# A change to a kernel

A Trainium2 kernel in raw Bass. Each change is traced through the code before it is run; then its result is given, and at the end why.

## The inputs

From the reference program:

~~~python
kernel_name = 'mk_seq_preln_d1_jaxref_r2_e58ca8'
~~~

The reference program's inputs, by name, type and shape:

~~~text
L0_attn_x: float32 [16, 1024, 512]
L0_attn_A_log: float32 [512, 16]
L0_attn_D: float32 [512]
L0_attn_x_proj_w: float32 [96, 512]
L0_attn_dt_proj_w: float32 [512, 64]
L0_attn_dt_proj_b: float32 [512]
L0_ffn_attention_mask: float32 [4, 1, 2048, 2048]
L0_ffn_position_ids: int32 [4, 2048]
L0_ffn_router_w: float32 [512, 1]
L0_ffn_router_b: float32 [1]
L0_ffn_wq: float32 [512, 512]
L0_ffn_wk: float32 [512, 512]
L0_ffn_wv: float32 [512, 512]
L0_ffn_wo: float32 [512, 512]
L0_ffn_w1: float32 [512, 2048]
L0_ffn_w2: float32 [2048, 512]
L0_ffn_ln1: float32 [512]
L0_ffn_ln2: float32 [512]
~~~

## The kernel

This version passes the check below. Parts that the changes do not touch are left out, as marked.

~~~python
from contextlib import ExitStack
import numpy as np
import concourse.bass as bass
from concourse import mybir
ALU = mybir.AluOpType
ACT = mybir.ActivationFunctionType
F32 = mybir.dt.float32
BF16 = mybir.dt.bfloat16
I32 = mybir.dt.int32
U32 = mybir.dt.uint32
AX = mybir.AxisListType
P = 128
EPS = 1e-5
B, L, D, N, R = 16, 1024, 512, 16, 64
CH = 32
NT = P // CH
CHUNKS = D // CH
GROUPS = N // NT
TILES = CHUNKS * GROUPS
TC = L // P
KD = D // P
HALF = 512
# ... lines 23 to 54 left out
LN2 = 7
# ... lines 56 to 59 left out
def psum_places():
    freed, user, place, before = [0, 1, 2], {2: (0, 0, "dx")}, {(0, 0, "dx"): 2}, {}
    for b in range(4):
        par = b % 2
        for c in range(CHUNKS):
            for use in (0, 1, 2, 3, "dx"):
# ... lines 66 to 71 left out
                assert place.setdefault(key, spot) == spot
                if spot in user:
                    was = user[spot]
                    before[key] = (was[0] - at[0], *was[1:])
                user[spot] = at
    return place, before
PLACE, BEFORE = psum_places()
# ... lines 79 to 85 stand in the diff
        def ps(name, shape, dt=F32):
# ... lines 87 to 93 stand in the diff
        nsum = sb("nsum", [P, CH])
        xproj = sb("xproj", [P, KD, R + 2 * N])
        dtw = sb("dtw", [R, D])
        dtb = sb("dtb", [P, KD])
        dcol = sb("dcol", [P, KD])
        dskip = sb("dskip", [P, KD, P])
        a_neg = sb("a_neg", [P, CHUNKS * GROUPS])
        rw = sb("rw", [P, D])
        rb = sb("rb", [P, 1])
        xr = sb("xr", [P, 2, TC, D])
        xh = sb("xh", [P, 2, D])
        xhT = sb("xhT", [P, 3, 2, L])
        xpT = sb("xpT", [P, L])
        te = sb("te", [P, L])
        tu = sb("tu", [P, L])
        delT = sb("delT", [P, KD, L])
        dxT = sb("dxT", [P, KD, L])
        bmat = sb("bmat", [P, GROUPS, L])
# ... lines 112 to 118 stand in the diff
        r2 = sb("r2", [P, 9, TC])
        m1 = sb("m1", [P, 3, TC])
        m2 = sb("m2", [P, 3, TC])
        inp = sb("inp", [P, GROUPS, L])
        hid = sb("hid", [P, GROUPS, L])
        ch = sb("ch", [P, GROUPS, L])
        ysb = sb("ysb", [P, 2 * P])
        delr = sb("delr", [P, 2, L])
        dxr = sb("dxr", [P, 2, L])
        consts_in = sem("consts_in")
# ... lines 129 to 135 stand in the diff
        del_rep = [sem("del_rep_even"), sem("del_rep_odd")]
        dx_rep = [sem("dx_rep_even"), sem("dx_rep_odd")]
        repeating = sem("repeating")
        refining = sem("refining")
# ... lines 140 to 144 left out
        hid_ready = sem("hid_ready")
# ... lines 146 to 149 left out
        y_added = sem("y_added")
# ... lines 151 to 156 left out
        ln1 = sem("ln1")
        ln1_act = sem("ln1_act")
        ln2 = sem("ln2")
        ln2_act = sem("ln2_act")
        xh_ready = sem("xh_ready")
        eps_ready = sem("eps_ready")
        dx_made = [sem(f"dx_made_{k}") for k in range(KD)]
        pool_input = sem("pool_input")
        dskip_ready = sem("dskip_ready")
# ... lines 166 to 173 stand in the diff
        def inputs(b, c, g):
            return b * (TILES - len(OWN_AT)) + c * GROUPS + g - sum(p < c for p in OWN_AT)
        def pool_inputs(b, c):
# ... lines 177 to 179 left out
        def batches(body):
            for b in range(nb_run):
                body(b, b % 2)
        def is_last(b):
            return isinstance(b, int) and b == nb_run - 1
        block = ctx.enter_context(nc.Block())
        @block.sync
        def _(sp):
            HT = TC // 2
            def load_x(b, par, h):
                if has(b, 2):
                    sp.wait_ge(out_done[h], b * 16 - 16)
# ... lines 192 to 194 left out
            def store_x1(b, par):
                sp.wait_ge(y_added, b * CHUNKS + CHUNKS)
                sp.dma_start(x1_dram[b].rearrange("(t p) d -> p t d", p=P), xr[:, par]).then_inc(x1_out, 16)
            def store_out(b, par, h):
                sp.wait_ge(out_made, b * TC + (h + 1) * HT)
                sp.dma_start(out[b].rearrange("(t p) d -> p t d", p=P)[:, h * HT:(h + 1) * HT],
                             xr[:, par, h * HT:(h + 1) * HT]).then_inc(out_done[h], 16)
            def repeat(b, c):
                k, r = c // NT, CH * (c % NT)
                if r == 0:
                    sp.wait_ge(dx_made[k], b + 1)
                    sp.sem_inc(repeating, 1)
                if has(b, 1) or c >= 2:
                    sp.wait_ge(dx_ready, b * CHUNKS + c - 1)
                    if c >= 2 and c - 2 in OWN_AT:
                        sp.sem_inc(repeating, 1)
                        sp.wait_ge(pool_input, pool_inputs(b, c - 2))
                    elif c < 2 and c - 2 + CHUNKS in OWN_AT:
                        sp.sem_inc(repeating, 1)
                        sp.wait_ge(pool_input, pool_inputs(b - 1, c - 2 + CHUNKS))
                for n in range(NT):
                    sp.dma_start(dxr[n * CH:(n + 1) * CH, c % 2], dxT[r:r + CH, k]).then_inc(dx_rep[c % 2], 16)
                if has(b, 1) or c >= 2:
                    sp.wait_ge(decay_ready, tile(b, c - 1, 0))
                for n in range(NT):
                    sp.dma_start(delr[n * CH:(n + 1) * CH, c % 2], delT[r:r + CH, k]).then_inc(del_rep[c % 2], 16)
            def store_bc(b):
                sp.wait_ge(aux_emptied, b * NUSE + TC + 2)
                sp.sem_inc(repeating, 1)
                if has(b, 1):
                    for s in b_in + c_in:
                        sp.wait_ge(s, b * 16 * NT)
                sp.dma_start(bc_dram, xpT[R:R + 2 * N]).then_inc(bc_out, 16)
            def spread(b, g, which):
                if g == 0 and which == 0:
                    sp.wait_ge(bc_out, b * 16 + 16)
                    sp.sem_inc(repeating, 1)
                if has(b, 1):
                    if which == 0 and g == OWN and CHUNKS - 1 in OWN_AT:
                        sp.wait_ge(pool_input, pool_inputs(b - 1, CHUNKS - 1))
                    elif which == 0:
                        sp.wait_ge(inp_ready, inputs(b - 1, CHUNKS - 1, g) + 1)
                    else:
                        sp.wait_ge(ch_ready, tile(b - 1, CHUNKS - 1, g) + 1)
# ... lines 239 to 245 left out
            for dst, src in ((ident[:], ident_c), (nsum[:], nsum_c), (xproj[:], w_xproj), (dtw[:], w_dt),
                             (dtb[:], dt_b), (dcol[:], D_col), (a_neg[:], A_log), (rw[:], router_w),
                             (rb[:], router_b)):
                sp.dma_start(dst, src).then_inc(consts_in, 16)
# ... lines 250 to 256 left out
            def body(b, par):
                final = is_last(b)
                for c in range(CHUNKS):
# ... lines 260 to 264 left out
                    elif not final:
# ... lines 266 to 277 left out
                    if c == CHUNKS - 2:
                        for g in range(GROUPS):
                            spread(b + 1, g, 0)
                    if c == CHUNKS - 1:
                        for g in range(2, GROUPS):
# ... lines 283 to 294 stand in the diff
        def _(pe):
            def aux_free(b, key):
                u = USE[key]
                if has(b, 1) or u > 0:
                    pe.wait_ge(aux_emptied, b * NUSE + u)
            def turn_xhat(b, t):
                aux_free(b, ("xhat", t))
                pe.wait_ge(xh_ready, b * TC + t + 1)
                for k in range(KD):
                    last = pe.transpose(aux[:, k * P:(k + 1) * P], xh[:, t % 2, k * P:(k + 1) * P], ident[:])
                last.then_inc(aux_full, 1)
            def project(b, par, h, ks=range(KD)):
                if 0 in ks:
                    aux_free(b, ("proj", h))
                for k in ks:
                    last = pe.matmul(aux[0:R + 2 * N, :], xproj[:, k, :],
                                     xhT[:, xhat_slot(k, par)[0], xhat_slot(k, par)[1], h * HALF:(h + 1) * HALF],
# ... lines 312 to 330 left out
            def sum_states(b, par, c, g):
                if g == 0 and (has(b, 1) or c > 0):
                    pe.wait_ge(y_added, b * CHUNKS + c)
# ... lines 334 to 390 left out
                                if PROJECT[h][k] == (c, g):
                                    project(b + 1, 1 - par, h, (k,))
            batches(body)
# ... lines 394 to 400 stand in the diff
                act.wait_ge(aux_full, b * NUSE + USE[key] + 1)
            def normalise(b, par, t):
                if t == 0:
                    act.wait_ge(ln1, b * LN1 + LN1)
                if t >= 2:
                    act.wait_ge(aux_full, b * NUSE + t - 1)
                elif has(b, 1):
                    act.wait_ge(aux_full, b * NUSE - NUSE + TC - 1 + t)
                nc.scalar.activation(xh[:, t % 2, :], xr[:, par, t, :], ACT.Identity, scale=r1[:, 4, t:t + 1],
# ... lines 410 to 427 left out
            def z_half(b, k, h):
# ... lines 429 to 438 left out
                nc.scalar.activation(te[:, half], aux[:], ACT.Abs, bias=dtb[:, k:k + 1]).then_inc(z_act, 1)
                nc.scalar.activation(dxT[:, k, half], aux[:], ACT.Relu, bias=dtb[:, k:k + 1])\
                    .then_inc(aux_emptied, 1)
            def exp_log(b, k, parts=(0, 1, 2)):
                n = b * KD * ZACT + k * ZACT
                if 0 in parts:
                    act.wait_ge(z_act, n + 2)
                    nc.scalar.activation(te[:], te[:], ACT.Exp, scale=-1.0).then_inc(z_act, 1)
                if 1 in parts:
# ... lines 448 to 450 left out
                    nc.scalar.activation(tu[:], te[:], ACT.Identity, bias=1.0).then_inc(z_act, 1)
                    nc.scalar.activation(delT[:, k, :], te[:], ACT.Ln, bias=1.0).then_inc(z_act, 1)
# ... lines 453 to 455 left out
            def copy_step(b, k, h):
                aux_filled(b, ("s", k, h))
                nc.scalar.activation(delT[:, k, h * HALF:(h + 1) * HALF], aux[:], ACT.Copy).then_inc(aux_emptied, 1)
# ... lines 459 to 472 stand in the diff
                        nc.scalar.activation(m[:, 1, :], m[:, 0, :], ACT.Copy, scale=-1.0 / D).then_inc(chain_act, 1)
                    else:
                        t = i - 9
                        nc.scalar.activation(squares[:, norm, i % 2], xr[:, par, t, :], ACT.Square,
                                             bias=m[:, 1, t:t + 1], accum_out=m[:, 2, t:t + 1])\
                            .then_inc(chain_act, 1)
            def ln1_sums(b, par, steps):
                if 0 in steps:
                    for h in range(2):
                        act.wait_ge(x_in[par][h], (b - par) * 8 + 16)
                    if has(b, 1):
                        act.wait_ge(ln1, b * LN1)
                sums(b, par, steps, 0, m1, ln1_act)
                if 16 in steps:
                    rstd(b, ln1_act, r1, m1)
            def ln2_sums(b, par, steps):
                if 0 in steps:
                    act.wait_ge(y_added, b * CHUNKS + CHUNKS)
# ... lines 491 to 497 stand in the diff
                n = b * LN_ACT + 17
                act.wait_ge(chain_act, n)
                nc.scalar.activation(r[:, 0, :], m[:, 2, :], ACT.Identity, scale=1.0 / D, bias=eps[:])\
                    .then_inc(chain_act, 1)
                act.wait_ge(chain_act, n + 1)
                nc.scalar.activation(r[:, 1, :], r[:, 0, :], ACT.Ln).then_inc(chain_act, 1)
                act.wait_ge(chain_act, n + 2)
                nc.scalar.activation(r[:, 2, :], r[:, 1, :], ACT.Exp, scale=-0.5).then_inc(chain_act, 1)
            def make_out(b, par, t):
                if t % 4 == 0:
                    act.wait_ge(ln2, b * LN2 + LN2 - 1)
                    act.wait_ge(router_sum, b * TC + t + 4)
                    act.wait_ge(x1_out, b * 16 + 16)
                nc.scalar.activation(xr[:, par, t, :], xr[:, par, t, :], ACT.Identity, scale=r2[:, 7, t:t + 1],
                                     bias=r2[:, 6, t:t + 1]).then_inc(out_made, 1)
            def place_free(b, par, c, use):
# ... lines 514 to 516 left out
                if was == "dx":
                    act.wait_ge(inp_ready, inputs(b + back, was_c, 0) + GROUPS - (was_c in OWN_AT))
                else:
                    act.wait_ge(hid_ready, tile(b + back, was_c, was) + 1)
# ... lines 521 to 527 left out
            def copy_dx(b, par, c):
                act.wait_ge(dx_rep[c % 2], (b * (CHUNKS // 2) + c // 2 + 1) * 16 * NT)
                place_free(b, par, c, "dx")
                nc.scalar.activation(place[:, PLACE[par, c, "dx"], :], dxr[:, c % 2, :], ACT.Copy).then_inc(dx_ready, 1)
            def copy_y(b, c):
                act.wait_ge(ch_summed, tile(b, c, GROUPS - 1) + 1)
# ... lines 534 to 536 left out
            def copy_x1(b, par, c):
# ... lines 538 to 540 left out
                nc.scalar.activation(xr[:, par, :, c * CH:(c + 1) * CH].rearrange("p (q t) d -> p t q d", t=2),
                                     ps_y[:, 2 * P:4 * P].rearrange("p (t q d) -> p t q d", t=2, q=4),
                                     ACT.Copy).then_inc(y_added, 1)
# ... lines 544 to 638 left out
        def _(dve):
            def make_input(b, par, c, g):
# ... lines 641 to 644 left out
                if has(b, 1) or c > 0:
                    dve.wait_ge(hid_ready, tile(b, c, g) - GROUPS + 1)
                nc.vector.tensor_tensor(inp[:, g, :], place[:, PLACE[par, c, "dx"], :], bmat[:, g, :], ALU.mult).then_inc(inp_ready, 1)
            def scan(b, par, c, g):
# ... lines 649 to 653 left out
                if has(b, 1) or c > 0:
                    dve.wait_ge(ch_ready, tile(b, c, g) - GROUPS + 1)
                nc.vector.tensor_tensor_scan(hid[:, g, :], place[:, PLACE[par, c, g], :], inp[:, g, :],
                                             0.0, ALU.mult, ALU.add).then_inc(hid_ready, 1)
            def router(b, par, h):
                if h == 0:
# ... lines 660 to 662 left out
                    dve.wait_ge(ln2_act, b * LN_ACT + 9)
# ... lines 664 to 671 left out
            for k in range(KD):
                nc.vector.tensor_scalar(dskip[:, k, :], ident[:], dcol[:, k:k + 1], None, ALU.mult)\
                    .then_inc(dskip_ready, 1)
            for g in range(GROUPS):
                make_input(0, 0, 0, g)
            def body(b, par):
                final = is_last(b)
                other = 1 - par
                for c in range(CHUNKS):
                    for g in range(GROUPS):
# ... lines 682 to 684 left out
                    for g in range(GROUPS):
                        if g == OWN and (c + 1) % CHUNKS in OWN_AT:
                            continue
                        if c < CHUNKS - 1:
                            make_input(b, par, c + 1, g)
# ... lines 690 to 700 stand in the diff
                pool.wait_ge(chain_act, b * LN_ACT + LN_ACT)
                n = b * per
                nc.gpsimd.tensor_tensor(r[:, 3, :], r[:, 2, :], r[:, 2, :], ALU.mult).then_inc(chain, 1)
# ... lines 704 to 706 left out
                pool.sem_inc(refining, 1)
                nc.gpsimd.tensor_scalar(r[:, 3, :], r[:, 5, :], -0.5, 1.5, ALU.mult, ALU.add).then_inc(chain, 1)
# ... lines 709 to 712 left out
            def ln1_finish(b):
                if has(b, 1):
                    pool.wait_ge(xh_ready, b * TC)
                newton(b, m1, r1, ln1, ln1_act, LN1)
            def ln2_finish(b):
# ... lines 718 to 720 left out
                pool.sem_inc(refining, 1)
                nc.gpsimd.tensor_scalar(r2[:, 7, :], r2[:, 4, :], 1.0, None, ALU.add).then_inc(ln2, 1)
            def route(b):
                pool.wait_ge(router_sum, b * TC + TC)
                nc.gpsimd.tensor_tensor(r2[:, 3, :], r2[:, 8, :], r2[:, 4, :], ALU.mult).then_inc(ln2, 1)
                pool.wait_ge(ln2, b * LN2 + LN2)
                pool.sem_inc(refining, 1)
                nc.gpsimd.tensor_tensor(wcol[:, bass.ds(b * TC, TC)], r2[:, 3, :], rb[:].to_broadcast([P, TC]),
                                        ALU.add).then_inc(wcol_ready, 1)
            def make_input(b, c):
                pool.wait_ge(dx_rep[c % 2], (b * (CHUNKS // 2) + c // 2 + 1) * 16 * NT)
                pool.wait_ge(hid_ready, tile(b, c, 0))
                nc.gpsimd.tensor_tensor(inp[:, OWN, :], dxr[:, c % 2, :], bmat[:, OWN, :], ALU.mult)\
                    .then_inc(pool_input, 1)
            def delta(b, par, k, step):
                n = b * 2 * 3 + k * 3
                if step == 0:
                    pool.wait_ge(z_act, b * KD * ZACT + k * ZACT + ZACT)
                    nc.gpsimd.tensor_tensor(tu[:], tu[:], te[:], ALU.add).then_inc(delta_step, 1)
                elif step == 1:
                    pool.wait_ge(delta_step, n + 1)
                    nc.gpsimd.tensor_tensor(delT[:, k, :], delT[:, k, :], tu[:], ALU.add).then_inc(delta_step, 1)
# ... lines 743 to 755 left out
            def body(b, par):
                final = is_last(b)
                for c in range(CHUNKS):
                    for g in range(GROUPS):
                        pool.wait_ge(hid_ready, tile(b, c, g) + 1)
                        if c == 0:
                            pool.wait_ge(c_in[g], (b + 1) * 16 * NT)
                        if has(b, 1) or c > 0:
                            pool.wait_ge(ch_summed, tile(b, c, g) - GROUPS + 1)
                        nc.gpsimd.tensor_tensor(ch[:, g, :], hid[:, g, :], cmat[:, g, :],
                                                ALU.mult).then_inc(ch_ready, 1)
                        if (c, g) in DELTA:
# ... lines 768 to 770 left out
                            elif not final:
# ... lines 772 to 781 left out
            for k, steps in ((0, 4), (1, 3)):
                for step in range(steps):
                    delta(0, 0, k, step)
# ... lines 785 to 791 stand in the diff
BM, SM = 4, 2048
LOWEST = -3.0e38
MAGIC = 12582912.0
# ... lines 795 to 798 left out
BANK_USES = {
    "t0": ["up0", "up2", "gT0", "gT2", "hnT", "v"],
    "t1": ["h2T", "up1", "up3", "gT1", "gT3"],
    "m0": ["q", "qT", "mask", "o"],
    "m1": ["k", "kT", "down", "attn"],
# ... lines 804 to 806 left out
def use_number(i, use):
    bank = BANK_OF[use]
    uses = BANK_USES[bank]
    ahead = len(AHEAD) if bank == "t0" else 0
    if isinstance(i, int) and i == -1:
        return AHEAD.index(use)
    if isinstance(i, int) and i == 0:
        return ahead + [u for u in uses if u not in MLP].index(use)
    skipped = sum(u in MLP for u in uses)
# ... lines 816 to 830 stand in the diff
        batch = sb("batch", [B, 3])
        inv = sb("inv", [P, HD // 2])
        w_qkv = sb("w_qkv", [P, 3, KD, D])
# ... lines 834 to 838 left out
        top = sb("top", [B, K])
        topi = sb("topi", [B, K], U32)
        rows_f = sb("rows_f", [B, 5, K])
# ... lines 842 to 844 left out
        idx_bc = sb("idx_bc", [P, B, K])
# ... lines 846 to 864 left out
        msel = sb("msel", [P, K])
        prob = sb("prob", [P, H, K])
# ... lines 867 to 874 left out
        wts = act_up[0:B].rearrange("p (e t) -> p e t", e=2)
# ... lines 876 to 878 left out
        sq2 = sb("sq2", [P, D], BF16)
        st = sb("st", [P, 6])
        v1 = sb("v1", [P, 2, 24])
# ... lines 882 to 888 stand in the diff
        cols_done = sem("cols_done")
        idxbc_full = sem("idxbc_full")
        pos_first = sem("pos_first")
        pos_in = sem("pos_in")
        angle = sem("angle")
        full = {b: sem(f"full_{b}") for b in banks}
        free = {b: sem(f"free_{b}") for b in banks}
# ... lines 896 to 899 left out
        norm = sem("norm")
# ... lines 901 to 915 left out
        def steps(eng, body):
# ... lines 917 to 934 left out
        def filled(eng, i, use):
            eng.wait_ge(full[BANK_OF[use]], use_number(i, use) + 1)
            return BANK_OF[use]
# ... lines 938 to 944 stand in the diff
                             (inv[:], inv_c)):
                sp.dma_start(dst, src).then_inc(setup_in, 16)
            for dst, src in ((w_qkv[:, 0], wq), (w_qkv[:, 1], wk), (w_qkv[:, 2], wv), (g1[:], ln1), (w_o[:], wo),
                             (g2[:], ln2), (w_1[:], w1), (w_2[:], w2)):
                sp.dma_start(dst, src).then_inc(loaded, 16)
        @block.gpsimd
        def _(pool):
            def take_index(a, dst, j):
                nc.gpsimd.tensor_copy(dst, cols_i[:, j, bass.ds(a, 1)]).then_inc(idx_copied, 1)
            def gather_x(a, par):
# ... lines 955 to 959 left out
                pool.sem_inc(gathering, 1)
                pool.indirect_dma_start(
                    out=xg[:, par, :], out_offset=None, in_=x1_dram,
                    in_offset=bass.IndirectOffsetOnAxis(ap=idx_x[:, par], axis=0)).then_inc(x_in[par], 16)
            def gather_mask(a, par):
# ... lines 965 to 968 left out
                pool.wait_ge(idx_copied, copied_before(a, "mask") + 1)
                pool.sem_inc(gathering, 1)
# ... lines 971 to 973 left out
            def scatter(m, pm):
# ... lines 975 to 977 left out
                pool.sem_inc(scattering, 1)
# ... lines 979 to 982 left out
            def copied_before(a, which):
# ... lines 984 to 988 left out
                at = ("x", "mask").index(which)
# ... lines 990 to 994 left out
            def body(i, par):
                if not (isinstance(i, int) and i >= B - 1):
                    gather_x(i + 1, 1 - par)
# ... lines 998 to 1004 stand in the diff
                    in_offset=bass.IndirectOffsetOnAxis(ap=cols_i[:, 1, b:b + 1], axis=0),
                ).then_inc(arrived, 16)
            gather_x(0, 0)
# ... lines 1008 to 1011 left out
            steps(pool, body)
        @block.tensor
        def _(pe):
            pe.wait_ge(setup_in, 16 * SETUP_DMAS)
            pe.wait_ge(topk, TOPK)
            for j in range(4):
                last = pe.transpose(one["t0"][:, j * B:(j + 1) * B], rows_f[:, j, :], ident[0:B, 0:B])
            last = pe.transpose(one["t0"][:, 4 * B:5 * B], top[:], ident[0:B, 0:B])
            last.then_inc(cols_full, 1)
            for b in range(B):
                last = pe.matmul(banks["s"][:, b // 4, (b % 4) * K:(b % 4 + 1) * K], sel16[:, b, :],
# ... lines 1023 to 1032 left out
            def turn_hn(i):
                pe.wait_ge(norm, (i + 1) * NORM + NORM)
                fill(pe, i, "hnT")
                turn("t0", hn)
            def values(i, ks=range(KD)):
                if 0 in ks:
                    pe.wait_ge(free["t0"], use_number(i, "hnT") + 1)
# ... lines 1040 to 1042 left out
                if KD - 1 in ks:
                    last.then_inc(full["t0"], 1)
            def down(i, j):
# ... lines 1046 to 1048 left out
                if j == 3:
                    last.then_inc(full["m1"], 1)
            pe.wait_ge(folded, FOLDED)
            pe.wait_ge(cols_done, 5)
            turn_hn(-1)
            pe.wait_ge(free["t0"], use_number(-1, "hnT") + 1)
            def body(i, par):
# ... lines 1056 to 1060 left out
                if not mlp(i):
                    values(-1)
                    pe.wait_ge(cols_done, 6)
# ... lines 1064 to 1074 left out
                if mlp(i):
                    pe.wait_ge(free["t1"], use_number(i, "h2T") + 1)
# ... lines 1077 to 1079 left out
                if attention(i):
# ... lines 1081 to 1090 left out
                    last.then_inc(full["m0"], 1)
                    pe.wait_ge(free["m0"], use_number(i, "qT") + 1)
                    pe.wait_ge(free["m1"], use_number(i, "kT") + 1)
# ... lines 1094 to 1120 left out
                if attention(i):
                    pe.wait_ge(free["s"], use_number(i, "aT") + 1)
                    pe.wait_ge(free["t0"], use_number(i - 1, "v") + 1)
# ... lines 1124 to 1131 left out
                    last.then_inc(full["m0"], 1)
                    if not final(i):
                        values(i)
                    pe.wait_ge(free["m0"], use_number(i, "o") + 1)
# ... lines 1136 to 1139 left out
        def _(act):
# ... lines 1141 to 1151 left out
            def inverse_root(chain, n, chain_act, na, var, spare, root):
                act.wait_ge(chain, n)
                nc.scalar.activation(spare, var, ACT.Ln).then_inc(chain_act, 1)
                act.wait_ge(chain_act, na + 1)
                nc.scalar.activation(root, spare, ACT.Exp, scale=-0.5).then_inc(chain_act, 1)
            def prepare(a, par):
                v = v1[:, par, :]
                inverse_root(norm, a * NORM + 8, norm_act, a * 5, v[:, 0:1], v[:, 7:8], v[:, 2:3])
                act.wait_ge(norm, a * NORM + 13)
# ... lines 1161 to 1166 left out
            def copy_ahead(i, par):
                if not (isinstance(i, int) and i == -1):
                    act.wait_ge(full["m1"], use_number(i, "k") + 1)
                copy(i, "hnT", hnT[:])
            def copy_v(i, par):
                if not (isinstance(i, int) and i <= 0):
                    act.wait_ge(full["m0"], use_number(i - 1, "o") + 1)
                copy(i, "v", vsb[:, par, :])
            def sine_and_cosine(first, last, steps):
                act.wait_ge(angle, steps)
# ... lines 1177 to 1218 left out
            steps(act, body)
        @block.vector
        def _(dve):
            V = nc.vector
            chain = [0]
            def link(ins):
# ... lines 1225 to 1237 stand in the diff
                link(V.tensor_scalar(rows_f[:, j, :], rows_f[:, 4, :], scale, batch[:, j:j + 1], ALU.mult, ALU.add))
            link(V.tensor_scalar(rows_f[:, 3, :], top[:], top[:, K - 1:K], None, ALU.is_le))
            assert chain[0] == TOPK
            dve.wait_ge(cols_full, 1)
            t0 = one["t0"]
            for j in range(3):
                V.tensor_copy(cols_i[:, j, :], t0[:, j * B:(j + 1) * B]).then_inc(cols_done, 1)
            V.tensor_copy(notsel[:], t0[:, 3 * B:4 * B]).then_inc(cols_done, 1)
            V.tensor_copy(wsel[:], t0[:, 4 * B:5 * B]).then_inc(cols_done, 1)
            def newton(sem_, at, r0, v, t, u, r):
# ... lines 1248 to 1251 left out
                V.tensor_scalar(t, u, -0.5, 1.5, ALU.mult, ALU.add).then_inc(sem_, 1)
# ... lines 1253 to 1257 left out
            def statistics(a, par):
# ... lines 1259 to 1261 left out
                if not (isinstance(a, int) and a == 0):
                    dve.wait_ge(full["t0"], use_number(a - 2, "hnT") + 1)
                if not (isinstance(a, int) and a <= 1):
                    dve.wait_ge(norm2, (a - 2) * NORM2 + 1)
                V.bn_stats(st[:], xg[:, par, :]).then_inc(norm, 1)
                dve.wait_ge(norm, at + 1)
                V.tensor_tensor(c(3), st[:, 1:2], st[:, 4:5], ALU.add).then_inc(norm, 1)
                V.tensor_tensor(c(4), st[:, 1:2], st[:, 4:5], ALU.subtract).then_inc(norm, 1)
                V.tensor_tensor(c(5), st[:, 2:3], st[:, 5:6], ALU.add).then_inc(norm, 1)
                dve.wait_ge(norm, at + 4)
                V.tensor_scalar(c(1), c(3), 0.5, None, ALU.mult).then_inc(norm, 1)
                V.tensor_tensor(c(6), c(4), c(4), ALU.mult).then_inc(norm, 1)
                V.tensor_scalar(c(5), c(5), 1.0 / D, EPS, ALU.mult, ALU.add).then_inc(norm, 1)
                dve.wait_ge(norm, at + 7)
                V.scalar_tensor_tensor(c(0), c(6), 0.25, c(5), ALU.mult, ALU.add).then_inc(norm, 1)
            def centre(a, par):
# ... lines 1278 to 1281 left out
                V.tensor_scalar(xn[:, par, :], xg[:, par, :], c(1), c(6), ALU.subtract, ALU.mult).then_inc(norm, 1)
            def mean_square(a, par):
                dve.wait_ge(norm_act, a * 5 + 3)
                V.tensor_scalar(column(par, 9), column(par, 8), 1.0 / D, 1e-6, ALU.mult, ALU.add).then_inc(norm, 1)
            def scale_rows(a, par):
# ... lines 1287 to 1289 left out
                dve.wait_ge(norm, at + 14)
                newton(norm, at + 14, c(11), c(9), c(12), c(13), c(14))
                V.tensor_scalar(hn[:], xn[:, par, :], c(14), None, ALU.mult).then_inc(norm, 1)
            def make_base(a, par):
                if not (isinstance(a, int) and a <= 1):
                    dve.wait_ge(row_ready, a - 1)
                V.scalar_tensor_tensor(base[:, par, :], xn[:, par, :], notsel[:, bass.ds(a, 1)], xg[:, par, :],
                                       ALU.mult, ALU.add).then_inc(based, 1)
            dve.wait_ge(cols_done, 5)
# ... lines 1299 to 1325 left out
            V.tensor_copy(idx_bc[:].rearrange("p b k -> p (b k)"),
                          banks["s"][:].rearrange("p j k -> p (j k)")).then_inc(cols_done, 1)
            dve.wait_ge(cols_done, 6)
            dve.wait_ge(angle, ANGLE + 2)
            def one_hot(a):
                if not (isinstance(a, int) and a == 0):
                    dve.wait_ge(full["m0"], use_number(a - 1, "mask") + 1)
# ... lines 1333 to 1335 left out
            def rotate(i, j):
# ... lines 1337 to 1344 left out
                if not (isinstance(i, int) and i == 0):
                    dve.wait_ge(full[("m0", "m1")[j]], use_number(i - 1, ("qT", "kT")[j]) + 1)
# ... lines 1347 to 1354 left out
                V.tensor_tensor(y[:, :, 1, :], y[:, :, 1, :], r[:, :, 1, :], ALU.add).then_inc(rope, 1)
            def body(i, par):
# ... lines 1357 to 1359 left out
                if attention(i):
                    for j, use in enumerate(("q", "k")):
                        rotate(i, j)
                        dve.wait_ge(rope, i * ROPE + 6 * j + 4)
                        dve.sem_inc(free[BANK_OF[use]], 1)
                    one_hot(a)
                    bank = filled(dve, i, "GT")
                    V.tensor_scalar(GT[:], banks["s"][:, 0:2, :].rearrange("p j (k t) -> p (j k) t", t=P),
                                    LOWEST, None, ALU.max).then_inc(free[bank], 1)
# ... lines 1369 to 1376 left out
                    V.tensor_copy(msel[:], one[bank][:, 0:K]).then_inc(free[bank], 1)
                    filled(dve, i, "scores")
                    dve.wait_ge(free[bank], use_number(i, "mask") + 1)
# ... lines 1380 to 1388 left out
                    V.tensor_reduce(mx[:, 0, :], p3, AX.X, ALU.max).then_inc(soft, 1)
# ... lines 1390 to 1396 left out
                    V.tensor_reduce(mx[:, 1, :], p3, AX.X, ALU.add).then_inc(soft, 1)
# ... lines 1398 to 1410 left out
                if mlp(i):
                    bank = filled(dve, i, "down")
                    V.tensor_tensor(x1f[:, pm, :], one[bank], x1f[:, pm, :], ALU.add).then_inc(free[bank], 1)
# ... lines 1414 to 1417 left out
                    V.scalar_tensor_tensor(row[:, pm, :], x1f[:, pm, :], wsel[:, bass.ds(m, 1)], base[:, pm, :],
                                           ALU.mult, ALU.add).then_inc(row_ready, 1)
                if attention(i):
# ... lines 1421 to 1425 left out
                    V.tensor_tensor(x1f[:, par, :], one[bank], xn[:, par, :], ALU.add).then_inc(norm2, 1)
                    dve.wait_ge(norm2, n2 + 1)
                    dve.sem_inc(free[bank], 1)
                    dve.wait_ge(norm2_act, a * 3 + 1)
                    V.tensor_scalar(v[:, 17:18], v[:, 16:17], 1.0 / D, 1e-6, ALU.mult, ALU.add).then_inc(norm2, 1)
                    dve.wait_ge(norm2_act, a * 3 + 3)
                    newton(norm2, n2 + 2, v[:, 19:20], v[:, 17:18], v[:, 20:21], v[:, 21:22], v[:, 22:23])
                    V.tensor_scalar(h2[:, par, :], x1f[:, par, :], v[:, 22:23], None, ALU.mult).then_inc(norm2, 1)
            steps(dve, body)
NORM = 19
# ... lines 1436 to 1450 stand in the diff
    m = np.arange(P)
    batch_rows = np.zeros((B, B, P), np.float32)
    batch_rows[np.arange(B), np.arange(B)] = 1
    b = np.arange(B)
    bm = np.minimum(b, BM - 1)
    inv = 1.0 / np.float32(10000.0) ** (np.arange(0, HD, 2, dtype=np.float32) / np.float32(HD))
    return {
        "ident": np.eye(P, dtype=np.float32),
        "state_sum": (m[:, None] % CH == np.arange(CH)[None]).astype(np.float32),
        "batch_rows": batch_rows,
        "token": (m[:, None] + P * np.arange(TC)[None]).astype(np.float32),
        "batch_first": np.stack([b * L, bm * SM, bm * SM * (SM // L)], 1).astype(np.float32),
        "inv_freq": np.broadcast_to(inv.astype(np.float32), (P, HD // 2)),
    }
def kernel(**inputs):
# ... lines 1466 to 1472 left out
    arrays = {
# ... lines 1474 to 1479 left out
        "router_w": np.broadcast_to(i["L0_ffn_router_w"].reshape(1, D), (P, D)),
        "router_b": np.broadcast_to(i["L0_ffn_router_b"].reshape(1, 1), (P, 1)),
        "mask": i["L0_ffn_attention_mask"].reshape(-1, L),
        "pos": i["L0_ffn_position_ids"].reshape(-1, 1),
        "ln1": i["L0_ffn_ln1"].reshape(KD, P).T,
        "ln2": i["L0_ffn_ln2"].reshape(KD, P).T,
    }
    for name in ("wq", "wk", "wv", "wo", "w1", "w2"):
        arrays[name] = rows(i[f"L0_ffn_{name}"])
    arrays.update(shape_constants(np))
    arrays = {k: np.ascontiguousarray(v) for k, v in arrays.items()}
    nc = bacc.Bacc("TRN2", target_bir_lowering=False, num_devices=1, dynamic_dma_scratch_size=8192)
    a = {k: nc.dram_tensor(f"in_{k}", v.shape, mybir.dt.from_np(v.dtype), kind="ExternalInput").ap()
# ... lines 1493 to 1500 stand in the diff
~~~

## The check

Each version is built for the chip and then run in the instruction-level simulator with its race detector on. The run must end, and the outputs must be finite and agree with the reference within bounds. A version can fail by a data race, a semaphore race, a deadlock, NaN or inf, wrong values, a read of memory that it has not written, or a refusal by the build. The simulator fills memory that was never written with NaN and refuses most reads of bytes that still belong to an earlier tile.

## Change 1, to the kernel above

~~~diff
--- before.py
+++ after.py
@@ -79,7 +79,7 @@
 def xhat_slot(k, par):
     return (0, k) if k < 2 else (1 + par, k - 2)
 def scan_phase(nc, semaphores, x, A_log, w_xproj, w_dt, dt_b, D_col, router_w, router_b, ident_c, nsum_c, bc_dram,
-               x1_dram, w_dram, out, nb_run=B):
+               x1_dram, out, place, nb_run=B):
     with ExitStack() as ctx:
         def sb(name, shape, dt=F32):
             return ctx.enter_context(nc.sbuf_tensor(name, shape, dt))
@@ -87,7 +87,6 @@
             return ctx.enter_context(nc.psum_tensor(name, shape, dt))
         def sem(name):
             return semaphores.enter_context(nc.semaphore(name))
-        place = ps("place", [P, 3, L])
         ps_y = ps("ps_y", [P, HALF])
         aux = ps("aux", [P, HALF])
         ident = sb("ident", [P, P])
@@ -112,7 +111,6 @@
         cmat = sb("cmat", [P, GROUPS, L])
         junk = sb("junk", [P, D], BF16)
         wcol = sb("wcol", [P, B * TC])
-        wrow = te[:, 0:P]
         eps = sb("eps", [P, 1])
         squares = sb("squares", [P, 2, 2, D], BF16)
         r1 = sb("r1", [P, 9, TC])
@@ -129,7 +127,6 @@
         x_in = [[sem(f"x_in_{p}{h}") for h in "ab"] for p in ("even", "odd")]
         x1_out = sem("x1_out")
         out_done = [sem("out_done_a"), sem("out_done_b")]
-        w_out = sem("w_out")
         bc_out = sem("bc_out")
         b_in = [sem(f"b_in_{g}") for g in range(GROUPS)]
         c_in = [sem(f"c_in_{g}") for g in range(GROUPS)]
@@ -166,8 +163,8 @@
         router_sum = sem("router_sum")
         wcol_ready = sem("wcol_ready")
         out_made = sem("out_made")
+        last_summed = sem("last_summed")
         wt_ready = sem("wt_ready")
-        wrow_ready = sem("wrow_ready")
         NCONST = 9
         def tile(b, c, g):
             return b * TILES + c * GROUPS + g
@@ -283,12 +280,8 @@
                             spread(b + 1, g, 1)
             batches(body)
             store_x1(nb_run - 1, 1)
-            sp.wait_ge(wrow_ready, 1)
-            sp.dma_start(w_dram.rearrange("b (t p) -> (b t) p", p=P)[0:nb_run * TC], wrow[0:nb_run * TC])\
-                .then_inc(w_out, 16)
             for h in range(2):
                 store_out(nb_run - 1, 1, h)
-            sp.wait_ge(w_out, 16)
             sp.wait_ge(bc_out, 16 * nb_run)
             sp.wait_ge(x1_out, 16 * nb_run)
         @block.tensor
@@ -394,7 +387,11 @@
             turn_y(nb_run - 1, 1, CHUNKS - 1)
             pe.wait_ge(wcol_ready, nb_run)
             pe.wait_ge(aux_emptied, nb_run * NUSE)
-            pe.transpose(aux[0:nb_run * TC, 0:P], wcol[:, 0:nb_run * TC], ident[:]).then_inc(wt_ready, 1)
+            pe.wait_ge(hid_ready, tile(nb_run - 1, CHUNKS - 1, GROUPS - 1) + 1)
+            for t in range(TC):
+                last = pe.transpose(place[0:nb_run, 0, t * P:(t + 1) * P],
+                                    wcol[:].rearrange("p (b t) -> p t b", t=TC)[:, t], ident[:])
+            last.then_inc(wt_ready, 1)
         @block.scalar
         def _(act):
             def aux_filled(b, key):
@@ -459,14 +456,18 @@
             def copy_rw(b, emptied):
                 act.wait_ge(aux_emptied, emptied)
                 nc.scalar.activation(aux[:], rw[:], ACT.Copy).then_inc(rw_ready, 1)
-            def sums(b, par, steps, norm, m, chain_act):
+            def sums(b, par, steps, norm, m, chain_act, shared=()):
                 n = b * LN_ACT
                 for i in steps:
                     if i in (8, 9):
                         act.wait_ge(chain_act, n + i)
                     elif has(b, 1) or i >= 2:
                         act.wait_ge(chain_act, n + max(i - 1, 0))
-                    if i < 8:
+                    if i == 8 and norm == 1 and is_last(b):
+                        act.wait_ge(last_summed, 1)
+                    if i in shared:
+                        act.sem_inc(chain_act, 1)
+                    elif i < 8:
                         nc.scalar.activation(squares[:, norm, i % 2], xr[:, par, i, :], ACT.Identity,
                                              accum_out=m[:, 0, i:i + 1]).then_inc(chain_act, 1)
                     elif i == 8:
@@ -491,7 +492,7 @@
                     if has(b, 1):
                         act.wait_ge(ln2, b * LN2)
                         act.wait_ge(router_sum, b * TC)
-                sums(b, par, steps, 1, m2, ln2_act)
+                sums(b, par, steps, 1, m2, ln2_act, range(4, 8) if is_last(b) else ())
                 if 16 in steps:
                     rstd(b, ln2_act, r2, m2)
             def rstd(b, chain_act, r, m):
@@ -690,11 +691,12 @@
                         elif not final:
                             make_input(b + 1, other, 0, g)
             batches(body)
+            dve.wait_ge(y_added, nb_run * CHUNKS)
+            dve.wait_ge(ln2, (nb_run - 1) * LN2)
+            nc.vector.tensor_reduce(m2[:, 0, 4:8], xr[:, 1, 4:8, :], AX.X, ALU.add).then_inc(last_summed, 1)
             last = nb_run - 1
             for h in range(2):
                 router(last, 1, h)
-            dve.wait_ge(wt_ready, 1)
-            nc.vector.tensor_copy(wrow[0:nb_run * TC], aux[0:nb_run * TC, 0:P]).then_inc(wrow_ready, 1)
         @block.gpsimd
         def _(pool):
             def newton(b, m, r, chain, chain_act, per):
@@ -785,7 +787,7 @@
             batches(body)
             ln2_finish(nb_run - 1)
             route(nb_run - 1)
-    return out_done
+    return out_done, wt_ready
 K = 128
 KS = K - 1
 H, HD, F = 16, 32, 2048
@@ -816,15 +818,17 @@
     if isinstance(i, int) and i == B:
         return i * len(uses) - skipped + [u for u in uses if u in MLP].index(use)
     return ahead + i * len(uses) - skipped + uses.index(use)
-def ffn_phase(nc, semaphores, w_dram, x1_dram, out, mask, pos, wq, wk, wv, wo, w1, w2, ln1, ln2, ident_c, sel16_c, token_c,
+def ffn_phase(nc, semaphores, place, wt_ready, x1_dram, out, mask, pos, wq, wk, wv, wo, w1, w2, ln1, ln2, ident_c, sel16_c, token_c,
               batch_c, inv_c, out_done):
     with ExitStack() as ctx:
         def sb(name, shape, dt=F32):
             return ctx.enter_context(nc.sbuf_tensor(name, shape, dt))
         def sem(name):
             return semaphores.enter_context(nc.semaphore(name))
-        banks = {name: ctx.enter_context(nc.psum_tensor(f"ps_{name}", [P, n, HALF], F32))
-                 for name, n in (("s", 4), ("t0", 1), ("t1", 1), ("m0", 1), ("m1", 1))}
+        places = place[:].rearrange("p a (j t) -> p (a j) t", t=HALF)
+        banks = {"s": places[:, 0:4], "t0": places[:, 4:5], "t1": places[:, 5:6]}
+        for name in ("m0", "m1"):
+            banks[name] = ctx.enter_context(nc.psum_tensor(f"ps_{name}", [P, 1, HALF], F32))
         one = {name: banks[name][:, 0, :] for name in ("t0", "t1", "m0", "m1")}
         ident = sb("identf", [P, P])
         token = sb("token", [P, TC])
@@ -882,7 +886,6 @@
         mx = sb("mx", [P, 3, H])
         setup_in = sem("setup_in")
         loaded = sem("loaded")
-        wts_in = sem("wts_in")
         folded = sem("folded")
         topk = sem("topk")
         cols_full = sem("cols_full")
@@ -938,7 +941,6 @@
         block = ctx.enter_context(nc.Block())
         @block.sync
         def _(sp):
-            sp.dma_start(wts[:, 0, :], w_dram).then_inc(wts_in, 16)
             for h in range(2):
                 sp.wait_ge(out_done[h], 16 * B)
             for dst, src in ((ident[:], ident_c), (sel16[:], sel16_c), (token[:], token_c), (batch[:], batch_c),
@@ -998,7 +1000,7 @@
                     gather_mask(i + 1, 1 - par)
                 if mlp(i):
                     scatter(i - 1, 1 - par)
-            pool.wait_ge(cols_done, 5)
+            pool.wait_ge(cols_done, 3)
             def gather_pos(b, arrived):
                 pool.indirect_dma_start(
                     out=pos_i[:, b:b + 1], out_offset=None, in_=pos,
@@ -1225,13 +1227,16 @@
                 chain[0] += 1
                 ins.then_inc(topk, 1)
                 dve.wait_ge(topk, chain[0])
-            dve.wait_ge(wts_in, 16)
+            dve.wait_ge(wt_ready, 1)
             for r in range(K // 8):
                 now, then = wts[:, r % 2, :], wts[:, 1 - r % 2, :]
+                if r == 0:
+                    now = banks["s"][0:B, 0:2, :].rearrange("p j t -> p (j t)")
                 eight = slice(8 * r, 8 * r + 8)
                 link(V.max(top[:, eight], now))
                 link(V.max_index(topi[:, eight], top[:, eight], now))
-                link(V.match_replace(then, top[:, eight], now, LOWEST))
+                if r < K // 8 - 1:
+                    link(V.match_replace(then, top[:, eight], now, LOWEST))
             link(V.tensor_copy(rows_f[:, 4, :], topi[:]))
             dve.wait_ge(setup_in, 16 * SETUP_DMAS)
             for j, scale in enumerate((1.0, 1.0, 2.0)):
@@ -1436,15 +1441,16 @@
 NORM2 = 7
 ROPE = 12
 SOFT = 5
-TOPK = 3 * (K // 8) + 5
+TOPK = 3 * (K // 8) + 4
 ANGLE = 9
 FOLDED = 3 * KD + KD
-def layernorm_scan_and_chosen_tokens(nc, a, out, x1_dram, w_dram, bc_dram):
+def layernorm_scan_and_chosen_tokens(nc, a, out, x1_dram, bc_dram):
     with ExitStack() as semaphores:
-        out_done = scan_phase(
+        place = semaphores.enter_context(nc.psum_tensor("place", [P, 3, L], F32))
+        out_done, wt_ready = scan_phase(
                    nc, semaphores, a["x"], a["A_log"], a["w_xproj"], a["w_dt"], a["dt_b"], a["D_col"],
-                   a["router_w"], a["router_b"], a["ident"], a["state_sum"], bc_dram, x1_dram, w_dram, out)
-        ffn_phase(nc, semaphores, w_dram, x1_dram.rearrange("b l d -> (b l) d"), out.rearrange("b l d -> (b l) d"),
+                   a["router_w"], a["router_b"], a["ident"], a["state_sum"], bc_dram, x1_dram, out, place)
+        ffn_phase(nc, semaphores, place, wt_ready, x1_dram.rearrange("b l d -> (b l) d"), out.rearrange("b l d -> (b l) d"),
                   a["mask"], a["pos"], a["wq"], a["wk"], a["wv"], a["wo"], a["w1"], a["w2"], a["ln1"], a["ln2"],
                   a["ident"], a["batch_rows"], a["token"], a["batch_first"], a["inv_freq"], out_done)
 def shape_constants(np):
@@ -1493,8 +1499,7 @@
          for k, v in arrays.items()}
     out = nc.dram_tensor("out_rows", (B, L, D), mybir.dt.float32, kind="ExternalOutput").ap()
     x1 = nc.dram_tensor("x1_rows", (B, L, D), mybir.dt.float32, kind="Internal").ap()
-    w = nc.dram_tensor("router_weights", (B, L), mybir.dt.float32, kind="Internal").ap()
     bc = nc.dram_tensor("b_and_c", (2 * N, L), mybir.dt.float32, kind="Internal").ap()
-    layernorm_scan_and_chosen_tokens(nc, a, out, x1, w, bc)
+    layernorm_scan_and_chosen_tokens(nc, a, out, x1, bc)
     r = run_bass_kernel_spmd(nc, [{f"in_{k}": v for k, v in arrays.items()}], core_ids=[0])
     return r.results[0]["out_rows"]
~~~

### Trace

1. Hunks in order.
 - `scan_phase` takes `place` and loses `w_dram`; its own `ps("place")` goes.
 - `wrow` (a view of `te`) and the semaphores `w_out` and `wrow_ready` go; `last_summed` comes.
 - sync tail: the store of `wrow` and the wait on `w_out` go.
 - PE tail: one transpose into `aux` becomes eight into `place[0:nb_run, 0, ...]`, behind a new `hid_ready` wait.
 - `sums`: steps 4 to 7 of the last batch's second norm become `act.sem_inc`, and step 8 waits `last_summed`.
 - DVE tail: a `tensor_reduce` into `m2[:, 0, 4:8]`; the copy to `wrow` goes.
 - ffn: `s`, `t0`, `t1` become views of `place`; `wts_in` and its DMA go; Pool waits `cols_done` 3; round 0 of the top-k reads PSUM, the last `match_replace` goes, `TOPK` loses one.
 - The top-level function allocates `place` and loses `w_dram`; `kernel` drops the DRAM tensor `w`.

2. PSUM space. `place` is 3*1024*4 = 12288 bytes, six banks. Phase one adds `ps_y` and `aux`: eight. Phase two keeps the six and adds `m0` and `m1`, after the inner `ExitStack` has released `ps_y` and `aux`: eight. `rearrange("p a (j t) -> p (a j) t", t=HALF)` gives [128, 6, 512], one bank per index; 0:4, 4:5 and 5:6 cover it exactly. Uses such as `banks["s"][:, b // 4, ...]` index a view as they did a tensor. It fits.

3. Final transposes. `wcol[:].rearrange("p (b t) -> p t b", t=TC)[:, t]` is [128, 16], step 8: column b*8+t. With `ident[:]` [128, 128] the output is [16, 128], at `place[0:16, 0, t*128:(t+1)*128]`. For t=0 columns 0..127, t=3 columns 384..511 (end of bank 0), t=4 columns 512..639 (start of bank 1), t=7 columns 896..1023. No output crosses a bank. Row b then holds token t*128+p, the order of the old `"b (t p) -> (b t) p"`. Every column of `wcol` is written by `route`, and `pe.wait_ge(wcol_ready, nb_run)` stands before.

4. Is place 0 idle then? Its printed readers are DVE's scan and `make_input`. `hid_ready >= tile(15, 15, 3)+1`, if GROUPS is 16/4 = 4, is the last scan. Its inputs came from `inp_ready`, so the last `make_input` is earlier, and the decay values that ACT wrote were read by those scans. DVE is a strict FIFO. ACT's left-out lines may hold a further `copy_dx`, but a copy for a batch after the last would have no replicated input to wait on. The new wait covers the bank.

5. Handing over to phase two. `last.then_inc(wt_ready, 1)` sits on the eighth transpose; the Trainium skill's tensor engine page says that matmuls complete in program order, so one increment covers all eight. DVE does `dve.wait_ge(wt_ready, 1)` and then reads `banks["s"][0:B, 0:2, :]`, which is `place[0:16, 0, :]`. PE writes `s` or `t0` again only after `pe.wait_ge(topk, TOPK)`. `m0` and `m1` take over old `ps_y` and `aux`; PE fills them behind the same wait, and DVE's `router` is earlier in DVE's own queue.

6. Operands of round 0. `max` reads one PSUM tensor of 1024 elements over two banks. `max_index` and `match_replace` have `top` in SBUF and one PSUM input; the Trainium skill's PSUM page limits an instruction to one PSUM tensor input and exempts these match pairs. `then` is `wts[:, 1]` in SBUF. All start at partition 0.

7. Buffers by round. r=0 reads PSUM, writes `wts[:, 1]`. r=1 reads `wts[:, 1]`, writes `wts[:, 0]`, the first write of it. r=2 reads `wts[:, 0]`. r=15 reads `wts[:, 1]`, written at r=14, and replaces nothing. No unwritten byte is read. Links: 16*3-1 = 47, plus one copy, three `tensor_scalar`, one `is_le`: 52. `TOPK = 3*16 + 4` = 52, so the assert holds.

8. Waits that went with the removed DMA. `wts_in` stood behind sync's waits on `x1_out` and `bc_out`. Does Pool still gather `x1_dram` after it is stored? DVE waits `setup_in`, whose DMAs sync issues after phase one's `x1_out` wait and after `out_done`; `cols_done` follows. So the order remains. `cols_done` 3 means the three copies into `cols_i`, first in DVE's queue; Pool reads only `cols_i` in the printed gathers. The values of `wsel` and `notsel` are DVE's.

9. Aliased SBUF. DVE no longer waits on `wts_in`, whose DMA stood behind sync's `out_made` wait, before it writes `top`, `topi`, `wts` and `rows_f`. No SBUF address moves, since `wrow` was a view. Late readers, such as `make_out` with `r2`, depend on what the end of the block orders and on addresses in left-out lines; neither is printed.

10. The shared sums. DVE waits `y_added` 16*CHUNKS, so `xr[:, 1]` is complete (batch 15 has par 1), and `ln2` at 15*LN2, so the last use of `m2` is over. The reduce is [128, 4, 512] to [128, 4], SBUF to SBUF. ACT step 8 waits `last_summed` before reading `m[:, 0, :]`. `make_out` comes after `ln2`, hence after step 8, so xr is not overwritten early.

11. Cycle? Step 8 needs the reduce; the reduce needs `y_added` and `ln2` of the batch before, which ACT's step 0 needs already. `router(last)` comes after the reduce on DVE and waits `ln2_act` +9. No cycle among the printed lines.

12. Counts on `ln2_act`. Step 4 waits n+3 (steps 0..2) and then `act.sem_inc`. Can it fire before step 3's activation ends? By the Trainium skill's PSUM page a sequencer instruction waits only for dispatch, so yes. Step 5's wait n+4 may then be met by 0,1,2 and 4. What rests on it? Steps 5, 6 and 7 touch no memory, with waits n+4, n+5, n+6. Step 8 waits n+8: four activations and four increments, all needed, so step 3 is surely done. Router's n+9 and Pool's full count lie beyond. Values are safe on every schedule; only a detector that objects to the order of two increments from one engine could complain. That stays a doubt.

13. Weighing. Layout, counts, banks and memory ordering close. The riskiest new access is round 0's read of `place` across the two phases, closed by `dve.wait_ge(wt_ready, 1)`. The remaining risk is a semaphore complaint over step 12, then the aliasing of step 9. A pass is the forecast.

Verdict before the run: it passes the check (chance of passing: 66 in 100).

### Result

The version passed the check. It also gave the right result on a Trainium2 chip.

## Why change 1 passed

A near version read memory that it had not written, or went out of bounds:

~~~text
RuntimeError: Attempt to read data for psum tensor ps_s (id: 4) accessed memory that's potentially conflicting with
  - place (line 87, 
~~~

From that version to this one (the hunks that bear on the fault; 2 others are left out):

~~~diff
--- before.py
+++ after.py
@@ -88,5 +88,4 @@
         def sem(name):
             return semaphores.enter_context(nc.semaphore(name))
-        place = ps("place", [P, 3, L])
         ps_y = ps("ps_y", [P, HALF])
         aux = ps("aux", [P, HALF])
@@ -827,6 +826,8 @@
         def sem(name):
             return semaphores.enter_context(nc.semaphore(name))
-        banks = {name: ctx.enter_context(nc.psum_tensor(f"ps_{name}", [P, n, HALF], F32))
-                 for name, n in (("s", 4), ("t0", 1), ("t1", 1), ("m0", 1), ("m1", 1))}
+        places = place[:].rearrange("p a (j t) -> p (a j) t", t=HALF)
+        banks = {"s": places[:, 0:4], "t0": places[:, 4:5], "t1": places[:, 5:6]}
+        for name in ("m0", "m1"):
+            banks[name] = ctx.enter_context(nc.psum_tensor(f"ps_{name}", [P, 1, HALF], F32))
         one = {name: banks[name][:, 0, :] for name in ("t0", "t1", "m0", "m1")}
         ident = sb("identf", [P, P])
@@ -1446,8 +1447,9 @@
 def layernorm_scan_and_chosen_tokens(nc, a, out, x1_dram, bc_dram):
     with ExitStack() as semaphores:
+        place = semaphores.enter_context(nc.psum_tensor("place", [P, 3, L], F32))
         out_done, wt_ready = scan_phase(
                    nc, semaphores, a["x"], a["A_log"], a["w_xproj"], a["w_dt"], a["dt_b"], a["D_col"],
-                   a["router_w"], a["router_b"], a["ident"], a["state_sum"], bc_dram, x1_dram, out)
-        ffn_phase(nc, semaphores, wt_ready, x1_dram.rearrange("b l d -> (b l) d"), out.rearrange("b l d -> (b l) d"),
+                   a["router_w"], a["router_b"], a["ident"], a["state_sum"], bc_dram, x1_dram, out, place)
+        ffn_phase(nc, semaphores, place, wt_ready, x1_dram.rearrange("b l d -> (b l) d"), out.rearrange("b l d -> (b l) d"),
                   a["mask"], a["pos"], a["wq"], a["wk"], a["wv"], a["wo"], a["w1"], a["w2"], a["ln1"], a["ln2"],
                   a["ident"], a["batch_rows"], a["token"], a["batch_first"], a["inv_freq"], out_done)
~~~

The fragile place is top-k round 0, where phase two reads from PSUM what phase one's PE wrote: `now = banks["s"][0:B, 0:2, :]...`. Ordering comes from `dve.wait_ge(wt_ready, 1)`, but the near version also hands `wt_ready` to `ffn_phase`, its printed hunks do not touch that wait, and it was refused. What differs is who owns the bytes.

There `scan_phase` allocated `place` in its own `ExitStack`, and `ffn_phase` allocated a new tensor `ps_s`. The transposes had written under the name `place`. The message calls the read of `ps_s` potentially conflicting with `place`; the read is likely round 0's `V.max`. The deciding rule comes from the task's check and from the message: most reads of bytes that still belong to an earlier tensor are refused, this one among them, whatever the semaphores say.

This version allocates once, with `place = semaphores.enter_context(nc.psum_tensor("place", [P, 3, L], F32))` in the outer function. It makes `"s": places[:, 0:4]` a view of it, so the bytes are read under the name that wrote them. The six banks of `place` plus two more make eight in either phase, so keeping it live fits.

The trace in hindsight. The forecast was right. Steps 2, 3 and 5 decided it: one tensor viewed in both phases, outputs that stay within a bank, and a completion increment on the last transpose.

Step 13 is incomplete where it calls the access "closed by `dve.wait_ge(wt_ready, 1)`": the wait closes the order only, and the near version hands over the same semaphore and fails, so the single allocation of `place`, which step 2 only counted for space, is the closing line too.

The counts hold on recounting: 47 + 5 = 52 links, and 4 + 4 increments before step 8's wait. The pass settles step 12's doubt for this checker, and no race was reported for step 9's aliasing. Steps 4 and 9 rested partly on left-out lines.

To carry over. When a change passes data between two phases in on-chip memory instead of through DRAM, check that the reader uses the same allocation the writer used and that it stays live across both, besides checking the semaphore.
